# A change to a kernel

A Trainium2 kernel in raw Bass. Each change is traced through the code before it is run; then its result is given, and at the end why.

## The inputs

From the reference program:

~~~python
kernel_name = 'mk_seq_preln_d2_jaxref_r8_7530a3'
~~~

The reference program's inputs, by name, type and shape:

~~~text
L0_attn_h: float32 [4, 1024, 128]
L0_attn_Wqvk: float32 [128, 384]
L0_attn_Wo: float32 [128, 128]
L0_ffn_router_w: float32 [128, 8]
L0_ffn_gate_proj: float32 [8, 128, 352]
L0_ffn_up_proj: float32 [8, 128, 352]
L0_ffn_down_proj: float32 [8, 352, 128]
L1_attn_w_q: float32 [128, 128]
L1_attn_w_k: float32 [128, 32]
L1_attn_w_v: float32 [128, 32]
L1_attn_w_o: float32 [128, 128]
L1_attn_g: float32 [128]
L1_ffn_W1: float32 [128, 512]
L1_ffn_b1: float32 [512]
L1_ffn_quantum_phases: float32 [512]
L1_ffn_quantum_weights_real: float32 [512]
L1_ffn_quantum_weights_imag: float32 [512]
L1_ffn_W2: float32 [512, 128]
L1_ffn_b2: float32 [128]
~~~

## The kernel

This version passes the check below. Parts that the changes do not touch are left out, as marked.

~~~python
from contextlib import ExitStack
import numpy as np
import concourse.bass as bass
from concourse import mybir
F32 = mybir.dt.float32
BF16 = mybir.dt.bfloat16
ALU = mybir.AluOpType
ACT = mybir.ActivationFunctionType
AX = mybir.AxisListType.X
P = 128
B, S, D = 4, 1024, 128
H, HD, KV = 16, 8, 4
T = B * S // P
GT = 4
NG = T // GT
GW = GT * P
# ... lines 17 to 19 left out
FC = F1 // P
LN_EPS = 1e-5
RMS_EPS = float(np.finfo(np.float32).eps)
# ... lines 23 to 25 left out
SPL = 3
CROSS = SPL * SPL * HD
KROWS = CROSS + SPL
SLOTS = 4
PR = 8
HALF = 512
TWO_PI = 2.0 * np.pi
# ... lines 33 to 36 left out
AT_ONE = 1
class Chain:
    def __init__(self, eng, sem, own_wait=False):
        self.eng, self.sem, self.start, self.n, self.own_wait = eng, sem, 0, 0, own_wait
    def done(self, ins):
        self.n += 1
        ins.then_inc(self.sem, 1)
        self.eng.wait_ge(self.sem, self.start + self.n)
        if self.own_wait:
            self.eng.nop(nofuse=True)
    def loop(self, turn, each):
        self.first = self.start + self.n
        self.start, self.n = self.first + turn * each, 0
    def end_loop(self, turns, each):
        assert self.n == each, (self.n, each)
        self.start, self.n = self.first + turns * each, 0
# ... lines 53 to 94 left out
def build(nc, h_in, Wqvk, Wo0, router_w, gate_proj, up_proj, down_proj, w_q, w_k, w_v, w_o, g_rms,
          W1, b1, phases, w_real, w_imag, W2, b2, rope, out):
    q_parts = [nc.dram_tensor(f"q_parts{l}", (SPL, P, B * S), BF16, kind="Internal").ap() for l in range(2)]
    k_parts = [nc.dram_tensor(f"k_parts{l}", (SPL, r, B * S), BF16, kind="Internal").ap()
               for l, r in enumerate((P, KV * HD))]
    x_dram = h_in.rearrange("b (t p) d -> p (b t) d", p=P)
    out_dram = out.rearrange("b (t p) d -> p (b t) d", p=P)
    with ExitStack() as ctx:
        def sb(name, shape, dt=F32):
            return ctx.enter_context(nc.sbuf_tensor(name, shape, dt))
        def sem(name):
            return ctx.enter_context(nc.semaphore(name))
        x = sb("x", [P, T, D])
        attn = sb("attn", [P, T, D])
        v1 = sb("v1", [P, T, H * (HD + 1)])
        Q = sb("Q", [P, SLOTS, 4, S], BF16)
        K = sb("K", [P, SLOTS, 4, S], BF16)
        V = sb("V", [P, SLOTS, 8, 4 * (HD + 1)])
        probs = sb("probs", [P, PR, HALF])
# ... lines 114 to 119 left out
        spare = Q[:, :, :, :].rearrange("p s j n -> p (s j n)").bitcast(F32)
# ... lines 121 to 130 left out
        wqvk = sb("wqvk", [P, 3 * D])
        wo0 = sb("wo0", [P, D])
        wr = sb("wr", [P, E])
        wg = sb("wg", [P, E, F0])
        wu = sb("wu", [P, E, F0])
        wd = sb("wd", [P, len(FCH), E, D])
        wq1 = sb("wq1", [P, D])
        wk1 = sb("wk1", [P, KV * HD])
        wv1 = sb("wv1", [P, KV * HD])
        wo1 = sb("wo1", [P, D])
        gcol = sb("gcol", [P, 1])
        w1 = sb("w1", [P, F1])
        w2 = sb("w2", [P, FC, D])
        b1c = sb("b1c", [P, FC])
        th = sb("th", [P, FC])
        wrl = sb("wrl", [P, FC])
# ... lines 147 to 157 stand in the diff
        hT = sb("hT", [P, GW])
# ... lines 159 to 166 stand in the diff
        rb = sb("rb", [P, GT, E])
        rc = sb("rc", [P, GT, E])
        r1 = sb("r1", [P, GT])
        r2 = sb("r2", [P, GT])
        cmp1 = sb("cmp1", [P, GT, E, E])
        cmp2 = sb("cmp2", [P, GT, E, E])
        tc1 = sb("tc1", [P, FC])
        tc2 = sb("tc2", [P, FC])
        thr = sb("thr", [P, FC])
        thc = sb("thc", [P, FC])
        sin_th = sb("sin_th", [P, FC])
        cos_th = sb("cos_th", [P, FC])
        coef = sb("coef", [P, FC])
        argb = sb("argb", [P, FC])
        y = sb("y", [P, GT, D])
        ps = ctx.enter_context(nc.psum_tensor("ps", [P, 8, 512], F32))
# ... lines 183 to 198 stand in the diff
                "logits", "shifted", "exped", "weights")}
        moe = {n: sem("moe_" + n) for n in ("gate", "up", "silu", "mul", "down", "acc")}
        ff = {n: sem("ff_" + n) for n in
              ("attn_staged", "a_turned", "a_ready", "wo_out", "added", "stats", "rstd", "normed", "turned", "h_ready",
# ... lines 203 to 209 stand in the diff
            (w1[:, :], W1), (w2[:, :, :], W2.rearrange("(c p) d -> p c d", p=P)), (b1c[:, :], b1),
# ... lines 211 to 237 stand in the diff
                        heads = heads[:, 4 * q:4 * q + 4, :] if l == 0 else heads[:, q:H:KV, :]
                        for r in range(SPL):
                            row = (a * SPL + r) * HD
                            sp.dma_start(Q[row:row + HD, q, :, :], heads).then_inc(loaded[l][q], 16)
                            keys = k_parts[l][r, :, bass.ts(b, S)].rearrange("(h i) n -> i h n", i=HD)
                            keys = keys[:, 4 * q:4 * q + 4, :] if l == 0 else keys[:, q:q + 1, :]
                            sp.dma_start(K[row:row + HD, q, 0:keys.shape[1], :], keys).then_inc(loaded[l][q], 16)
                    w = (HD + 1) * (4 if l == 0 else 1)
                    sp.dma_start(V[:, q, :, 0:w], v1[:, bass.ts(b, 8), w * q:w * q + w]).then_inc(loaded[l][q], 16)
                def negmax_rows(q, g):
                    sp.wait_ge(sl["negmaxT_ready"], g + 1)
                    for c in range(SPL):
                        sp.dma_start(Q[CROSS + c:CROSS + c + 1, q, :, :].rearrange("c j (i n) -> c (j i) n", n=P),
                                     negmaxT[32 * c:32 * c + 32, :]).then_inc(sl["negmax_rows"], 16)
                sp.wait_ge(consts, 6)
                sp.wait_ge(sl["v_taken"], NG + AT_ONE)
                for q in range(3):
                    load(0, q)
                negmax_rows(0, 0)
                def batch(b, final):
                    for q in range(4):
                        g = 4 * b + q
                        if q == 0 or not final:
                            sp.wait_ge(sl["o_turned"], 2 * g + AT_ONE)
                            load(b if q == 0 else b + 1, (q + 3) % 4)
                        if q < 3 or not final:
                            negmax_rows((q + 1) % 4, g + 1)
                with sp.Fori(0, B - 1) as b:
                    batch(b, False)
                batch(B - 1, True)
            with sp.Fori(0, NG) as u:
                sp.wait_ge(ff["y_ready"], u + 1 + AT_ONE)
                sp.dma_start(out_dram[:, bass.ts(u, GT), :], y[:, :, :]).then_inc(ff["stored"], 16)
            sp.wait_ge(ff["stored"], 16 * NG + AT_ONE)
        @block.gpsimd
        def _(pool):
            own = Chain(pool, pool_own, own_wait=True)
            own.done(pool.memset(ident[:, :], 0.0))
            own.done(pool.memset(identb[:, :], 0.0))
# ... lines 277 to 282 stand in the diff
            pool.affine_select(out=causal[:, :], in_=causal[:, :], compare_op=ALU.is_ge, fill=MASKED, base=0,
# ... lines 284 to 317 stand in the diff
                own.done(pool.tensor_scalar(turns[:, c, :], arg[:, c, :], 1.0, ROUND, ALU.mult, ALU.add))
                pool.tensor_scalar(turns[:, c, :], turns[:, c, :], -ROUND, 1.0,
                                   ALU.add, ALU.mult).then_inc(ff["turns"], 1)
            def add_b2(u):
                pool.wait_ge(ff["stored"], 16 * u + AT_ONE)
                pool.tensor_tensor(y[:, :, :], x[:, bass.ts(u, GT), :],
                                   b2r[:, :].unsqueeze(1).broadcast_to([P, GT, D]), ALU.add)\
                    .then_inc(ff["added"], 1)
            def feed_forward(u, before=True, now=True, following=True, more=True):
                for c in range(FC):
                    if now:
                        turn_counts(u, c)
                    if c == 2 and more:
# ... lines 331 to 336 left out
            with pool.Fori(0, NG - 3) as v:
                own.loop(v, 1 + FC)
                feed_forward(v + 1)
            own.end_loop(NG - 3, 1 + FC)
            feed_forward(NG - 2, more=False)
            feed_forward(NG - 1, following=False, more=False)
            feed_forward(NG, now=False, following=False, more=False)
        @block.tensor
        def _(pe):
            def turn(src, bank, done):
                for k in range(GT):
                    last = pe.transpose(ps[:, bank, k * P:(k + 1) * P], src[:, k, :], ident[:, :])
# ... lines 349 to 372 stand in the diff
                rows = HD + 1
                def pass_a(quad, slot, j, i):
                    n = 32 * quad + 8 * j + i
                    buf = score_a(i % 2)
                    kj = j if l == 0 else 0
                    if not isinstance(n, int) or n >= 2:
                        pe.wait_ge(sl["max_done"], n - 1)
                    w = hd.keys(i)
                    for c in range(0, w, 512):
                        e = min(c + 512, w)
                        diag = hd.causal and e == w
                        last = pe.matmul(buf[:, c:e], Q[0:CROSS, slot, j, i * P:(i + 1) * P],
                                         K[0:CROSS, slot, kj, c:e], start=True, stop=not diag)
                        if diag:
                            last = pe.matmul(buf[:, w - P:w], identb[:, :], causal[:, :],
                                             start=False, stop=True)
                    last.then_inc(sl["scores"], 1)
                def pass_b(g, q, m, j):
# ... lines 391 to 396 left out
                    last = pe.matmul(ps[:, 4 + j % 2, c:HALF], K[0:KROWS, q, kj, t * P:(t + 1) * P],
                                     Q[0:KROWS, q, j, h * HALF + c:(h + 1) * HALF], start=True, stop=not diag)
                    if diag:
                        last = pe.matmul(ps[:, 4 + j % 2, c:c + P], causal[:, :], identb[:, :],
                                         start=False, stop=True)
                    last.then_inc(sl["scoresT"], 1)
                def pv(g, q, m):
# ... lines 404 to 407 left out
                    for j in range(4):
# ... lines 409 to 411 left out
                        last = pe.matmul(ps[32 * j:32 * j + rows, PV_BANK, c:HALF],
# ... lines 413 to 422 left out
                def out_turn(g, h, turned_max):
# ... lines 424 to 426 left out
                    for k in range(4):
                        last = pe.transpose(ps[:, MISC, k * P:(k + 1) * P], oT[:, k * P:(k + 1) * P], ident[:, :])
# ... lines 429 to 463 left out
            def prepare(u, stage):
# ... lines 465 to 468 left out
                elif stage == 1:
                    pe.wait_ge(pre["a_ready"], u + 1)
                    pe.wait_ge(pre["weights"], u)
                    for k in range(GT):
                        last = pe.matmul(ps[:, 7, k * D:(k + 1) * D], aT[:, k * P:(k + 1) * P], wo0[:, :],
# ... lines 474 to 478 left out
                else:
                    pe.wait_ge(pre["h_ready"], u + 1)
                    for k in range(GT):
                        last = pe.matmul(ps[:, 7, k * E:(k + 1) * E], hT[:, k * P:(k + 1) * P], wr[:, :],
# ... lines 483 to 495 left out
            def down(u, e):
# ... lines 497 to 499 left out
                for k in range(GT):
                    for c, (f, w) in enumerate(FCH):
                        last = pe.matmul(ps[:, 4 + e % 2, k * D:(k + 1) * D],
# ... lines 503 to 513 left out
            def ff_prepare(u, stage):
# ... lines 515 to 517 left out
                elif stage == 1:
                    pe.wait_ge(ff["a_ready"], u + 1)
                    for k in range(GT):
                        pe.matmul(ps[:, 1, k * D:(k + 1) * D], aT[:, k * P:(k + 1) * P], wo1[:, :],
                                  start=True, stop=False)
                        last = pe.matmul(ps[:, 1, k * D:(k + 1) * D], aT[:, k * P:(k + 1) * P], ident[:, :],
# ... lines 524 to 535 left out
            def ff_out(u, c):
                pe.wait_ge(ff["relu"], FC * u + c + 1)
                if c == 0:
                    pe.wait_ge(ff["y_ready"], u + AT_ONE)
                for k in range(GT):
                    last = pe.matmul(ps[:, 6, k * D:(k + 1) * D], act1[:, c, k * P:(k + 1) * P], w2[:, c, :],
                                     start=(c == 0 and k == 0), stop=(c == FC - 1), skip_group_check=True)
                last.then_inc(ff["y_out"], 1)
            def feed_forward(u, before=True, now=True, following=True, more=True):
# ... lines 545 to 549 left out
                if more:
# ... lines 551 to 554 left out
                    ff_hidden(u, 2)
                if more:
                    ff_prepare(u + 2, 1)
                if now:
                    ff_hidden(u, 3)
                if before:
                    ff_out(u - 1, 2)
# ... lines 562 to 571 stand in the diff
                experts(u, True)
            experts(NG - 1, False)
            project(1)
            attention(1)
            for stage in range(3):
                ff_prepare(0, stage)
            for stage in range(2):
                ff_prepare(1, stage)
            feed_forward(0, before=False)
            with pe.Fori(0, NG - 3) as v:
                feed_forward(v + 1)
            feed_forward(NG - 2, more=False)
            feed_forward(NG - 1, following=False, more=False)
# ... lines 585 to 622 stand in the diff
                def negmax_copy(g):
                    act.wait_ge(sl["negmaxT_psum"], g + 1)
                    if not isinstance(g, int) or g > 0:
                        act.wait_ge(sl["negmax_rows"], 16 * SPL * g)
                    act.activation(negmaxT[:, :], ps[0:SPL * 32, MISC, 0:P // 2].bitcast(BF16),
                                   ACT.Copy).then_inc(sl["negmaxT_ready"], 1)
                negmax_copy(0)
                def batch(b, final):
                    for q in range(4):
                        g = 4 * b + q
                        for ev in hd.events:
                            if ev[0] == "B":
# ... lines 635 to 640 left out
                                act.activation(probs[:, (4 * m + j) % PR, c:HALF], ps[:, 4 + j % 2, c:HALF],
                                               ACT.Exp, scale=SCALE).then_inc(sl["exp_done"], 1)
                            elif ev[0] == "OC":
                                act.wait_ge(sl["pv_done"], G * g + hd.last_of_half[ev[1]] + 3)
                                act.activation(oT[:, :], ps[:, PV_BANK, :], ACT.Copy)\
                                    .then_inc(sl["o_copied"], 1)
# ... lines 647 to 651 left out
            def prepare(u, stage):
                if stage == 0:
                    act.wait_ge(pre["a_turned"], u + 1)
                    act.activation(aT[:, :], ps[:, 6, :], ACT.Copy).then_inc(pre["a_ready"], 1)
                elif stage == 2:
                    act.wait_ge(pre["turned"], u + 1)
                    act.wait_ge(pre["logits"], u)
                    act.activation(hT[:, :], ps[:, 6, :], ACT.Copy)
                    act.activation(hT_all[:, bass.ts(u, GW)], ps[:, 6, :], ACT.Copy).then_inc(pre["h_ready"], 1)
# ... lines 661 to 663 left out
            def experts(u, more):
                for e in range(E):
                    for c, (f, w) in enumerate(FCH):
                        n = 3 * (E * u + e) + c
                        par = (3 * e + c) % 2
                        act.wait_ge(moe["gate"], n + 1)
                        act.wait_ge(moe["mul"], n + 1)
# ... lines 671 to 677 stand in the diff
            with act.Fori(0, NG - 1) as u:
                experts(u, True)
            experts(NG - 1, False)
            project(1)
            attention(1)
            def ff_prepare(u, stage):
                if stage == 0:
                    act.wait_ge(ff["a_turned"], u + 1 + AT_ONE)
                    act.activation(aT[:, :], ps[:, 0, :], ACT.Copy).then_inc(ff["a_ready"], 1)
                else:
                    act.wait_ge(ff["turned"], u + 1)
                    act.activation(hT_all[:, bass.ts(u, GW)], ps[:, 7, :], ACT.Copy).then_inc(ff["h_ready"], 1)
            def hidden(u, c):
# ... lines 691 to 693 left out
                act.activation(arg[:, c, :], ps[:, 2 + c, :], ACT.Identity, bias=argb[:, c:c + 1],
                               scale=0.1 / TWO_PI).then_inc(ff["arg"], 1)
                act.activation(hid[:, c, :], ps[:, 2 + c, :], ACT.Identity, bias=b1c[:, c:c + 1])\
                    .then_inc(ff["hid"], 1)
            def sines(u, c):
                act.wait_ge(ff["reduced"], FC * u + c + 1)
                act.activation(arg[:, c, :], arg[:, c, :], ACT.Sin, scale=2.0 * PI_IN).then_inc(ff["sine"], 1)
# ... lines 701 to 724 left out
            with act.Fori(0, NG - 3) as v:
                feed_forward(v + 1)
            feed_forward(NG - 2, more=False)
            feed_forward(NG - 1, following=False, more=False)
            feed_forward(NG, now=False, following=False, more=False)
        @block.vector
# ... lines 731 to 737 stand in the diff
            def reduce_angle(dst, src):
                own.done(dve.tensor_scalar(tc1[:, :], src, 1.0 / TWO_PI, ROUND, ALU.mult, ALU.add))
                own.done(dve.tensor_scalar(tc1[:, :], tc1[:, :], ROUND, None, ALU.subtract))
# ... lines 741 to 759 stand in the diff
                    last = dve.bn_stats(stats[:, k, :], x[:, u * GT + k, :])
                own.done(last)
                apart(dve)
                for k in range(GT):
                    last = dve.bn_aggr(mv[:, k, :], stats[:, k, :])
                last.then_inc(ready, 1)
            def normalise(u, rstd_ready, dst, done):
                dve.wait_ge(rstd_ready, u + 1)
                for k in range(GT):
                    last = dve.tensor_scalar(dst[:, k, :], x[:, u * GT + k, :], mv[:, k, 0:1], rstd[:, k:k + 1],
                                             ALU.subtract, ALU.mult)
# ... lines 771 to 810 stand in the diff
                    n = 32 * quad + 8 * j + i
                    dve.wait_ge(sl["scores"], n + 1)
                    dve.tensor_reduce(rowmax[:, par, 8 * j + i:8 * j + i + 1], score_a(i % 2)[:, 0:hd.keys(i)],
                                      AX, ALU.max).then_inc(sl["max_done"], 1)
                def negmax_split(g, par):
                    dve.wait_ge(sl["max_done"], 32 * g + 32)
                    if not isinstance(g, int) or g > 0:
                        dve.wait_ge(sl["negmaxT_psum"], g)
                    mx = rowmax[:, par, :]
                    own.done(dve.tensor_scalar(negmax[:, 0, :], mx, -1.0, None, ALU.mult))
                    own.done(dve.scalar_tensor_tensor(negrest[:, :], mx, -1.0, negmax[:, 0, :],
                                                      ALU.mult, ALU.subtract))
                    own.done(dve.tensor_copy(negmax[:, 1, :], negrest[:, :]))
                    dve.tensor_tensor(negmax[:, 2, :], negrest[:, :], negmax[:, 1, :], ALU.subtract)\
                        .then_inc(sl["negmax_ready"], 1)
                def normalise_out(g, b, q, h):
                    dve.wait_ge(sl["o_turned"], 2 * g + h + 1 + AT_ONE)
# ... lines 828 to 832 left out
                    dve.tensor_tensor(dst, o[:, :, :, 0:HD], rden[:, :, :].unsqueeze(3).broadcast_to([P, 4, 4, HD]),
                                      ALU.mult).then_inc(sl["attn_done"], 1)
# ... lines 835 to 854 left out
                per = 4 * (3 + 2)
# ... lines 856 to 860 left out
            def prepare(u, stage):
# ... lines 862 to 870 left out
                elif stage == 3:
# ... lines 872 to 893 left out
                    dve.tensor_tensor(ew[:, bass.ts(u, GT), :], rc[:, :, :], over_e(r2[:, :]), ALU.mult)\
                        .then_inc(pre["weights"], 1)
            def multiply(u, e):
                for c, (f, w) in enumerate(FCH):
                    n = 3 * (E * u + e) + c
                    par = (3 * e + c) % 2
                    if c == 0 and e:
                        dve.wait_ge(moe["down"], E * u + e - 1 + AT_ONE)
                    dve.wait_ge(moe["silu"], n + 3)
                    dve.wait_ge(moe["up"], n + 1)
                    dve.tensor_tensor(acts[0:w, e % 2, c, :], ps[0:w, 2 + par, :], gated[0:w, par, :], ALU.mult)\
                        .then_inc(moe["mul"], 1)
            def accumulate(u, e):
                n = E * u + e
                dve.wait_ge(moe["down"], n + 1 + AT_ONE)
                dve.wait_ge(moe["acc"], n + 2)
                if e == 0:
                    dve.wait_ge(pre["weights"], u + 1)
                for k in range(GT):
                    xs = x[:, u * GT + k, :]
                    last = dve.scalar_tensor_tensor(xs, ps[:, 4 + e % 2, k * D:(k + 1) * D],
                                                    ew[:, u * GT + k, e:e + 1], xs, ALU.mult, ALU.add)
                last.then_inc(moe["acc"], 1)
            def experts(u, more):
                for e in range(E):
                    multiply(u, e)
                    if e:
                        accumulate(u, e - 1)
                    if more and e in (0, 3):
                        prepare(u + 1, e // 2)
# ... lines 924 to 931 stand in the diff
                prepare(0, stage)
            chain = 2 + 11
            with dve.Fori(0, NG - 1) as u:
                own.loop(u, chain)
                experts(u, True)
            own.end_loop(NG - 1, chain)
            experts(NG - 1, False)
            dve.wait_ge(moe["acc"], E * NG + 2)
            project(1)
            attention(1)
            dve.wait_ge(s[1]["attn_done"], 2 * NQ + AT_ONE)
            def ff_prepare(u, stage):
                if stage == 0:
                    dve.wait_ge(ff["a_turned"], u + AT_ONE)
                    dve.tensor_copy(tokens[:, :, :], attn[:, bass.ts(u, GT), :]).then_inc(ff["attn_staged"], 1)
# ... lines 947 to 951 left out
                else:
                    dve.wait_ge(ff["stats"], u + 1)
                    if not isinstance(u, int) or u > 0:
                        dve.wait_ge(ff["turned"], u)
                    normalise(u, ff["rstd"], tokens2, ff["normed"])
            def reduced(u, c):
                dve.wait_ge(ff["turns"], FC * u + c + 1)
                dve.tensor_tensor(arg[:, c, :], arg[:, c, :], turns[:, c, :], ALU.subtract)\
                    .then_inc(ff["reduced"], 1)
# ... lines 961 to 1000 left out
def rope_table():
    i = np.arange(HD)
    theta = np.power(np.float32(10000.0), (-2.0 * (i // 2) / HD).astype(np.float32))
# ... lines 1004 to 1006 left out
    return np.ascontiguousarray(np.tile(factor.T, (H, 1)), dtype=np.float32)
# ... lines 1008 to 1023 left out
~~~

## The check

Each version is built for the chip and then run in the instruction-level simulator with its race detector on. The run must end, and the outputs must be finite and agree with the reference within bounds. A version can fail by a data race, a semaphore race, a deadlock, NaN or inf, wrong values, a read of memory that it has not written, or a refusal by the build. The simulator fills memory that was never written with NaN and refuses most reads of bytes that still belong to an earlier tile. The race detector takes semaphore waits and drains, with what follows from them, as order. Queue order serves between TensorE's matmuls and transposes, except in the row-tile case below; on another engine it does not order a compute instruction's write after an earlier compute instruction's read, whatever the distance. It also counts as data races, when nothing orders them, two engines on one PSUM bank and 32-partition quadrant, reads included; two matmuls from different row tiles of one tiling mode into one bank and quadrant; and two Pool instructions in which different Q7 cores both read or both write the same 16 partitions, the cores being counted from each operand's start partition. A wait on an engine's compute instruction covers its earlier compute instructions. Most reads of SBUF or PSUM bytes last written under another tensor's name are refused, padding included.

## Change 1, to the kernel above

~~~diff
--- before.py
+++ after.py
@@ -147,11 +147,16 @@
         wim = sb("wim", [P, FC])
         b2r = sb("b2r", [P, D])
         ropeT = sb("ropeT", [P, S])
+        stats_all = sb("stats_all", [P, T, 6])
+        mv_all = sb("mv_all", [P, T, 2])
+        rstd_all = sb("rstd_all", [P, T])
+        rtmp_all = sb("rtmp_all", [P, T])
+        rms_all = sb("rms_all", [P, T])
+        power_all = sb("power_all", [P, T])
         stats = sb("stats", [P, GT, 6])
         mv = sb("mv", [P, GT, 2])
         rstd = sb("rstd", [P, GT])
         rtmp = sb("rtmp", [P, GT])
-        rms = sb("rms", [P, GT])
         power = sb("power", [P, GT])
         tokens = sb("tokens", [P, GT, D])
         tokens2 = sb("tokens2", [P, GT, D])
@@ -159,8 +164,8 @@
         aT = sb("aT", [P, GW])
         qk32 = probs[:, 0:2, :]
         rest = probs[:, 2:4, :]
-        parts = probs[:, 4:7, :].rearrange("p a n -> p (a n)").bitcast(BF16)\
-            .rearrange("p (a c n) -> p a c n", a=2, c=SPL)
+        parts = spare[:, B * S:B * S + 2 * SPL * GW].bitcast(BF16)\
+            .rearrange("p (two a c n) -> p two a c n", two=2, a=2, c=SPL)
         ew = sb("ew", [P, T, E])
         lower = sb("lower", [P, E, E])
         ra = sb("ra", [P, GT, E])
@@ -183,16 +188,19 @@
         def score_a(n):
             return ps[:, 2 * n:2 * n + 2, :].rearrange("p b n -> p (b n)")
         PV_BANK, MISC = 6, 7
-        x_in, w_in = sem("x_in"), sem("w_in")
+        x_in = [sem(f"x_in{b}") for b in range(B)]
+        wqvk_in, w_in = sem("wqvk_in"), sem("w_in")
         consts = sem("consts")
         vec, pool_own = sem("vector_own"), sem("gpsimd_own")
-        names = ("normed", "turned", "h_ready", "stats_ready", "rstd_ready", "q_out", "k_out", "v_out", "qk_sb",
-                 "v_taken", "split_done", "parts_written", "scores", "max_done", "negmax_ready", "negmaxT_psum",
+        names = ("normed", "turned", "h_ready", "stats", "stats_ready", "rstd_ready", "q_out", "k_out", "v_out",
+                 "qk_sb", "v_taken", "hi_done", "rest_done", "mid_done", "split_done", "scores", "max_done", "negmax_ready", "negmaxT_psum",
                  "negmaxT_ready", "negmax_rows", "scoresT", "exp_done", "pv_done", "o_copied", "o_turned",
                  "attn_done")
-        from_one = ("h_ready", "v_out", "qk_sb", "v_taken", "split_done", "parts_written", "o_copied", "o_turned",
+        from_one = ("qk_sb", "v_taken", "rest_done", "split_done", "o_copied", "o_turned",
                     "attn_done")
         s = [{n: sem(f"{n}{l}") for n in names} for l in range(2)]
+        for l in range(2):
+            s[l]["parts_written"] = [sem(f"parts_written{l}_{half}") for half in range(2)]
         loaded = [[sem(f"loaded{l}_{k}") for k in range(SLOTS)] for l in range(2)]
         pre = {n: sem("pre_" + n) for n in
                ("attn_staged", "a_turned", "a_ready", "wo_out", "stats", "rstd", "normed", "turned", "h_ready",
@@ -203,7 +211,7 @@
                "hidden", "arg", "hid", "turns", "reduced", "sine", "mixed", "relu", "y_out", "y_ready", "stored")}
         theta = {n: sem("theta_" + n) for n in ("reduced", "sines", "coef")}
         weights = [
-            (wqvk[:, :], Wqvk), (wo0[:, :], Wo0), (wr[:, :], router_w),
+            (wo0[:, :], Wo0), (wr[:, :], router_w),
             (wg[:, :, :], gate_proj.rearrange("e d f -> d e f")), (wu[:, :, :], up_proj.rearrange("e d f -> d e f")),
             *[(wd[0:w, c, :, :], down_proj[:, f:f + w, :].rearrange("e f d -> f e d")) for c, (f, w) in enumerate(FCH)],
             (wq1[:, :], w_q), (wk1[:, :], w_k), (wv1[:, :], w_v), (wo1[:, :], w_o), (gcol[:, :], g_rms),
@@ -211,27 +219,33 @@
             (th[:, :], phases), (wrl[:, :], w_real), (wim[:, :], w_imag),
             (b2r[:, :], b2.rearrange("(a d) -> a d", a=1).broadcast_to([P, D])), (ropeT[:, :], rope),
         ]
-        starting = [s[l][n] for l in range(2) for n in from_one] + [moe["down"]] + \
+        starting = [s[l][n] for l in range(2) for n in from_one] + [n for l in range(2) for n in s[l]["parts_written"]] + \
+            [moe["down"]] + \
             [ff[n] for n in ("arg", "y_ready", "a_turned", "stored")]
         block = ctx.enter_context(nc.Block())
         def apart(eng):
             eng.nop(nofuse=True)
         @block.sync
         def _(sp):
-            sp.dma_start(x[:, :, :], x_dram).then_inc(x_in, 16)
+            for b in range(B):
+                tiles = slice(b * (T // B), (b + 1) * (T // B))
+                sp.dma_start(x[:, tiles, :], x_dram[:, tiles, :]).then_inc(x_in[b], 16)
             for semaphore in starting:
                 sp.sem_inc(semaphore, 1)
             sp.sem_inc(ff["y_out"], FC)
             for l in range(2):
                 sl = s[l]
                 rows_k = P if l == 0 else KV * HD
-                with sp.Fori(0, NG) as u:
-                    sp.wait_ge(sl["split_done"], 2 * u + 2 + AT_ONE)
-                    sp.dma_start(q_parts[l][:, :, bass.ts(u, GW)].rearrange("c p n -> p c n"),
-                                 parts[:, 0, :, :]).then_inc(sl["parts_written"], 16)
-                    sp.dma_start(k_parts[l][:, :, bass.ts(u, GW)].rearrange("c p n -> p c n"),
-                                 parts[0:rows_k, 1, :, :]).then_inc(sl["parts_written"], 16)
-                sp.wait_ge(sl["parts_written"], 32 * NG + AT_ONE)
+                with sp.Fori(0, NG // 2) as v:
+                    for half in range(2):
+                        u = 2 * v + half
+                        sp.wait_ge(sl["split_done"], 2 * u + 2 + AT_ONE)
+                        sp.dma_start(q_parts[l][:, :, bass.ts(u, GW)].rearrange("c p n -> p c n"),
+                                     parts[:, half, 0, :, :]).then_inc(sl["parts_written"][half], 16)
+                        sp.dma_start(k_parts[l][:, :, bass.ts(u, GW)].rearrange("c p n -> p c n"),
+                                     parts[0:rows_k, half, 1, :, :]).then_inc(sl["parts_written"][half], 16)
+                for half in range(2):
+                    sp.wait_ge(sl["parts_written"][half], 32 * (NG // 2) + AT_ONE)
                 def load(b, q):
                     for a in range(SPL):
                         heads = q_parts[l][a, :, bass.ts(b, S)].rearrange("(h i) n -> i h n", i=HD)
@@ -277,6 +291,7 @@
             own.done(pool.memset(causal[:, :], 0.0))
             own.done(pool.memset(lower[:, :, :], 0.0))
             own.done(pool.memset(power[:, :], -0.5))
+            own.done(pool.memset(power_all[:, :], -0.5))
             for m in (ident, identb):
                 pool.affine_select(out=m[:, :], in_=m[:, :], compare_op=ALU.not_equal, fill=1.0, base=0,
                                    pattern=[[-1, P]], channel_multiplier=1).then_inc(consts, 1)
@@ -284,34 +299,41 @@
                                pattern=[[-1, P]], channel_multiplier=1).then_inc(consts, 1)
             pool.affine_select(out=lower[:, :, :], in_=lower[:, :, :], compare_op=ALU.is_ge, fill=1.0, base=0,
                                pattern=[[-1, E], [1, E]], channel_multiplier=0).then_inc(consts, 1)
-            own.done(pool.memset(v1[:, :, :], 1.0))
-            pool.memset(K[64:96, :, :, :], 1.0).then_inc(consts, 1)
-            def inverse(ready, done, u, with_rms=False):
+            pool.memset(v1[:, :, :], 1.0).then_inc(consts, 1)
+            pool.wait_ge(consts, 5)
+            apart(pool)
+            def inverse(ready, done, u):
                 pool.wait_ge(ready, u + 1)
                 apart(pool)
-                if not with_rms:
-                    own.done(pool.tensor_scalar(rtmp[:, :], mv[:, :, 1], LN_EPS, 1.0, ALU.add, ALU.mult))
-                    pool.tensor_tensor(rstd[:, :], rtmp[:, :], power[:, :], ALU.pow).then_inc(done, 1)
+                own.done(pool.tensor_scalar(rtmp[:, :], mv[:, :, 1], LN_EPS, 1.0, ALU.add, ALU.mult))
+                pool.tensor_tensor(rstd[:, :], rtmp[:, :], power[:, :], ALU.pow).then_inc(done, 1)
+            def inverse_all(l):
+                pool.wait_ge(s[l]["stats_ready"], 1)
+                apart(pool)
+                var = mv_all[:, :, 1]
+                own.done(pool.tensor_scalar(rtmp_all[:, :], var, LN_EPS, 1.0, ALU.add, ALU.mult))
+                if l == 0:
+                    pool.tensor_tensor(rstd_all[:, :], rtmp_all[:, :], power_all[:, :], ALU.pow)\
+                        .then_inc(s[l]["rstd_ready"], 1)
                     return
-                own.done(pool.tensor_scalar(rtmp[:, :], mv[:, :, 1], LN_EPS, 1.0, ALU.add, ALU.mult))
-                own.done(pool.tensor_tensor(rms[:, :], rtmp[:, :], power[:, :], ALU.pow))
-                own.done(pool.tensor_tensor(rtmp[:, :], mv[:, :, 1], rms[:, :], ALU.mult))
-                own.done(pool.tensor_tensor(rtmp[:, :], rtmp[:, :], rms[:, :], ALU.mult))
-                own.done(pool.tensor_scalar(rtmp[:, :], rtmp[:, :], RMS_EPS, 1.0, ALU.add, ALU.mult))
-                own.done(pool.tensor_tensor(rtmp[:, :], rtmp[:, :], power[:, :], ALU.pow))
-                pool.tensor_tensor(rstd[:, :], rms[:, :], rtmp[:, :], ALU.mult).then_inc(done, 1)
-            with pool.Fori(0, NG) as u:
-                own.loop(u, 1)
-                inverse(s[0]["stats_ready"], s[0]["rstd_ready"], u)
-            own.end_loop(NG, 1)
+                own.done(pool.tensor_tensor(rms_all[:, :], rtmp_all[:, :], power_all[:, :], ALU.pow))
+                own.done(pool.tensor_tensor(rtmp_all[:, :], var, rms_all[:, :], ALU.mult))
+                own.done(pool.tensor_tensor(rtmp_all[:, :], rtmp_all[:, :], rms_all[:, :], ALU.mult))
+                own.done(pool.tensor_scalar(rtmp_all[:, :], rtmp_all[:, :], RMS_EPS, 1.0, ALU.add, ALU.mult))
+                own.done(pool.tensor_tensor(rtmp_all[:, :], rtmp_all[:, :], power_all[:, :], ALU.pow))
+                pool.tensor_tensor(rstd_all[:, :], rms_all[:, :], rtmp_all[:, :], ALU.mult)\
+                    .then_inc(s[l]["rstd_ready"], 1)
+            inverse_all(0)
+            pool.wait_ge(s[0]["rstd_ready"], 1)
+            apart(pool)
+            pool.memset(K[64:96, :, :, :], 1.0).then_inc(consts, 1)
+            pool.wait_ge(consts, 6)
+            apart(pool)
             with pool.Fori(0, NG) as u:
                 own.loop(u, 1)
                 inverse(pre["stats"], pre["rstd"], u)
             own.end_loop(NG, 1)
-            with pool.Fori(0, NG) as u:
-                own.loop(u, 6)
-                inverse(s[1]["stats_ready"], s[1]["rstd_ready"], u, True)
-            own.end_loop(NG, 6)
+            inverse_all(1)
             def turn_counts(u, c):
                 pool.wait_ge(ff["arg"], FC * u + c + 1 + AT_ONE)
                 apart(pool)
@@ -349,24 +371,35 @@
                 last.then_inc(done, 1)
             def project(l):
                 sl = s[l]
-                with pe.Fori(0, NG) as u:
+                if l == 0:
+                    wq, wv, wk = (wqvk[:, n * D:(n + 1) * D] for n in range(3))
+                    rk, wd_v = P, D
+                else:
+                    wq, wk, wv, rk, wd_v = wq1[:, :], wk1[:, :], wv1[:, :], KV * HD, KV * HD
+                read = sl["rest_done"] if l == 0 else sl["qk_sb"]
+                def turned(u, half):
                     pe.wait_ge(sl["normed"], u + 1)
-                    pe.wait_ge(sl["h_ready"], u + AT_ONE)
-                    turn(tokens, 0, sl["turned"])
-                    pe.wait_ge(sl["h_ready"], u + 1 + AT_ONE)
-                    pe.wait_ge(sl["qk_sb"], 2 * u + AT_ONE)
-                    pe.wait_ge(sl["v_taken"], u + AT_ONE)
-                    if l == 0:
-                        wq, wv, wk = (wqvk[:, n * D:(n + 1) * D] for n in range(3))
-                        rk, wd_v = P, D
-                    else:
-                        wq, wk, wv, rk, wd_v = wq1[:, :], wk1[:, :], wv1[:, :], KV * HD, KV * HD
-                    pe.matmul(ps[:, 1, :], wq, hT[:, :], start=True, stop=True).then_inc(sl["q_out"], 1)
-                    pe.matmul(ps[0:rk, 2, :], wk, hT[:, :], start=True, stop=True).then_inc(sl["k_out"], 1)
+                    turn(tokens, 4 * half, sl["turned"])
+                def projected(u, half):
+                    h, bank = (hT, aT)[half], 4 * half
+                    pe.wait_ge(sl["h_ready"], u + 1)
+                    if not isinstance(u, int) or u >= 2:
+                        pe.wait_ge(read, 2 * u - 2 + AT_ONE)
+                        pe.wait_ge(sl["v_taken"], u - 1 + AT_ONE)
+                    pe.matmul(ps[:, bank + 1, :], wq, h[:, :], start=True, stop=True).then_inc(sl["q_out"], 1)
+                    pe.matmul(ps[0:rk, bank + 2, :], wk, h[:, :], start=True, stop=True).then_inc(sl["k_out"], 1)
                     for k in range(GT):
-                        last = pe.matmul(ps[:, 3, k * wd_v:(k + 1) * wd_v], hT[:, k * P:(k + 1) * P], wv,
+                        last = pe.matmul(ps[:, bank + 3, k * wd_v:(k + 1) * wd_v], h[:, k * P:(k + 1) * P], wv,
                                          start=True, stop=True)
                     last.then_inc(sl["v_out"], 1)
+                turned(0, 0)
+                turned(1, 1)
+                projected(0, 0)
+                with pe.Fori(0, NG // 2 - 1) as v:
+                    for half in range(2):
+                        turned(2 * v + half + 2, half)
+                        projected(2 * v + half + 1, 1 - half)
+                projected(NG - 1, 1)
             def attention(l):
                 sl, hd = s[l], LAYERS[l]
                 G, nB = hd.G, 4 * hd.G
@@ -562,10 +595,11 @@
                     ff_out(u - 1, 3)
                 if now:
                     ff_out(u, 0)
-            pe.wait_ge(consts, 6)
-            pe.wait_ge(w_in, 16 * len(weights))
+            pe.wait_ge(consts, 5)
+            pe.wait_ge(wqvk_in, 16)
             project(0)
             attention(0)
+            pe.wait_ge(w_in, 16 * len(weights))
             for stage in range(4):
                 prepare(0, stage)
             with pe.Fori(0, NG - 1) as u:
@@ -585,38 +619,57 @@
             feed_forward(NG, now=False, following=False, more=False)
         @block.scalar
         def _(act):
+            act.dma_start(wqvk[:, :], Wqvk).then_inc(wqvk_in, 16)
             for dst, src in weights:
                 act.dma_start(dst, src).then_inc(w_in, 16)
             act.sem_inc(moe["silu"], 2)
             for l in range(2):
                 act.sem_inc(s[l]["exp_done"], 2)
-            act.wait_ge(consts, 6)
-            act.wait_ge(w_in, 16 * len(weights))
-            act.wait_ge(theta["reduced"], 1)
-            act.activation(sin_th[:, :], thr[:, :], ACT.Sin).then_inc(theta["sines"], 1)
-            act.activation(cos_th[:, :], thc[:, :], ACT.Sin).then_inc(theta["sines"], 1)
             def project(l):
                 sl = s[l]
-                with act.Fori(0, NG) as u:
+                nh = H if l == 0 else KV
+                rows = (P, P if l == 0 else KV * HD)
+                def input_of(u, half):
+                    h = (hT, aT)[half]
                     act.wait_ge(sl["turned"], u + 1)
-                    act.wait_ge(sl["v_out"], u + AT_ONE)
+                    if not isinstance(u, int) or u >= 2:
+                        act.wait_ge(sl["v_out"], u - 1)
                     if l == 0:
-                        act.activation(hT[:, :], ps[:, 0, :], ACT.Copy).then_inc(sl["h_ready"], 1)
+                        act.activation(h[:, :], ps[:, 4 * half, :], ACT.Copy).then_inc(sl["h_ready"], 1)
                     else:
-                        act.activation(hT[:, :], ps[:, 0, :], ACT.Copy, scale=gcol[:, 0:1])\
+                        act.activation(h[:, :], ps[:, 4 * half, :], ACT.Copy, scale=gcol[:, 0:1])\
                             .then_inc(sl["h_ready"], 1)
-                    if l == 0:
-                        act.wait_ge(sl["split_done"], 2 * u + AT_ONE)
-                        act.wait_ge(sl["q_out"], u + 1)
-                        act.activation(qk32[:, 0, :], ps[:, 1, :], ACT.Copy).then_inc(sl["qk_sb"], 1)
-                        act.wait_ge(sl["k_out"], u + 1)
-                        act.activation(qk32[:, 1, :], ps[:, 2, :], ACT.Copy).then_inc(sl["qk_sb"], 1)
-                    nh = H if l == 0 else KV
-                    act.wait_ge(sl["v_out"], u + 1 + AT_ONE)
+                def body(v, half, more):
+                    u = 2 * v + half
+                    act.wait_ge(sl["parts_written"][half], 32 * v + AT_ONE)
+                    for n in range(2):
+                        r = rows[n]
+                        if l == 0:
+                            act.wait_ge(sl[("q_out", "k_out")[n]], u + 1)
+                            src = ps[0:r, 4 * half + 1 + n, :]
+                        else:
+                            act.wait_ge(sl["qk_sb"], 2 * u + n + 1 + AT_ONE)
+                            src = qk32[0:r, n, :]
+                        act.activation(parts[0:r, half, n, 0, :], src, ACT.Copy).then_inc(sl["hi_done"], 1)
+                    if more:
+                        input_of(u + 2, half)
+                    act.wait_ge(sl["v_out"], u + 1)
                     act.activation(v1[:, bass.ts(u, GT), 0:nh * (HD + 1)]
                                    .rearrange("p t (h i) -> p t h i", i=HD + 1)[:, :, :, 0:HD],
-                                   ps[:, 3, 0:GT * nh * HD].rearrange("p (t h i) -> p t h i", t=GT, i=HD),
+                                   ps[:, 4 * half + 3, 0:GT * nh * HD].rearrange("p (t h i) -> p t h i", t=GT, i=HD),
                                    ACT.Copy).then_inc(sl["v_taken"], 1)
+                    for n in range(2):
+                        r = rows[n]
+                        act.wait_ge(sl["rest_done"], 2 * u + n + 1 + AT_ONE)
+                        act.activation(parts[0:r, half, n, 1, :], rest[0:r, n, :], ACT.Copy)\
+                            .then_inc(sl["mid_done"], 1)
+                for half in range(2):
+                    input_of(half, half)
+                with act.Fori(0, NG // 2 - 1) as v:
+                    for half in range(2):
+                        body(v, half, True)
+                for half in range(2):
+                    body(NG // 2 - 1, half, False)
             def attention(l):
                 sl, hd = s[l], LAYERS[l]
                 G, nB = hd.G, 4 * hd.G
@@ -671,7 +724,11 @@
                         act.activation(gated[0:w, par, :], ps[0:w, par, :], ACT.Silu).then_inc(moe["silu"], 1)
                     if more and e in (1, 5, 7):
                         prepare(u + 1, e // 2)
+            act.wait_ge(consts, 5)
             project(0)
+            act.wait_ge(theta["reduced"], 1)
+            act.activation(sin_th[:, :], thr[:, :], ACT.Sin).then_inc(theta["sines"], 1)
+            act.activation(cos_th[:, :], thc[:, :], ACT.Sin).then_inc(theta["sines"], 1)
             attention(0)
             for stage in range(4):
                 prepare(0, stage)
@@ -731,7 +788,6 @@
         def _(dve):
             own = Chain(dve, vec)
             dve.sem_inc(moe["mul"], 2)
-            dve.memset(ps[:, PV_BANK, :], 0.0).then_inc(consts, 1)
             dve.sem_inc(moe["acc"], 2)
             for l in range(2):
                 dve.sem_inc(s[l]["pv_done"], 2)
@@ -741,19 +797,19 @@
                 own.done(dve.scalar_tensor_tensor(tc2[:, :], tc1[:, :], -C1, src, ALU.mult, ALU.add))
                 own.done(dve.scalar_tensor_tensor(tc2[:, :], tc1[:, :], -C2, tc2[:, :], ALU.mult, ALU.add))
                 own.done(dve.tensor_scalar(dst, tc2[:, :], PI_IN, -PI_IN, ALU.min, ALU.max))
-            dve.wait_ge(w_in, 16 * len(weights))
-            reduce_angle(thr[:, :], th[:, :])
-            own.done(dve.tensor_scalar(thc[:, :], thr[:, :], float(np.pi / 2), None, ALU.add))
-            own.done(dve.scalar_tensor_tensor(argb[:, :], b1c[:, :], 0.1, thr[:, :], ALU.mult, ALU.add))
-            own.done(dve.tensor_scalar(argb[:, :], argb[:, :], 1.0 / TWO_PI, None, ALU.mult))
-            reduce_angle(thc[:, :], thc[:, :])
-            dve.tensor_copy(thc[:, :], thc[:, :]).then_inc(theta["reduced"], 1)
-            dve.wait_ge(theta["sines"], 2)
-            own.done(dve.tensor_tensor(cos_th[:, :], cos_th[:, :], wrl[:, :], ALU.mult))
-            own.done(dve.tensor_tensor(sin_th[:, :], sin_th[:, :], wim[:, :], ALU.mult))
-            own.done(dve.tensor_tensor(cos_th[:, :], cos_th[:, :], sin_th[:, :], ALU.add))
-            own.done(dve.scalar_tensor_tensor(coef[:, :], cos_th[:, :], 0.1, wim[:, :], ALU.mult, ALU.mult))
-            CH_STATS = 4
+            def phases_terms():
+                dve.wait_ge(w_in, 16 * len(weights))
+                reduce_angle(thr[:, :], th[:, :])
+                own.done(dve.tensor_scalar(thc[:, :], thr[:, :], float(np.pi / 2), None, ALU.add))
+                own.done(dve.scalar_tensor_tensor(argb[:, :], b1c[:, :], 0.1, thr[:, :], ALU.mult, ALU.add))
+                own.done(dve.tensor_scalar(argb[:, :], argb[:, :], 1.0 / TWO_PI, None, ALU.mult))
+                reduce_angle(thc[:, :], thc[:, :])
+                dve.tensor_copy(thc[:, :], thc[:, :]).then_inc(theta["reduced"], 1)
+                dve.wait_ge(theta["sines"], 2)
+                own.done(dve.tensor_tensor(cos_th[:, :], cos_th[:, :], wrl[:, :], ALU.mult))
+                own.done(dve.tensor_tensor(sin_th[:, :], sin_th[:, :], wim[:, :], ALU.mult))
+                own.done(dve.tensor_tensor(cos_th[:, :], cos_th[:, :], sin_th[:, :], ALU.add))
+                own.done(dve.scalar_tensor_tensor(coef[:, :], cos_th[:, :], 0.1, wim[:, :], ALU.mult, ALU.mult))
             def statistics(u, ready):
                 apart(dve)
                 for k in range(GT):
@@ -771,40 +827,56 @@
                 last.then_inc(done, 1)
             def project(l):
                 sl = s[l]
+                rows = (P, P if l == 0 else KV * HD)
+                for b in range(B):
+                    if l == 0:
+                        dve.wait_ge(x_in[b], 16)
+                        apart(dve)
+                    with dve.Fori(0, T // B) as t:
+                        dve.bn_stats(stats_all[:, t + b * (T // B), :], x[:, t + b * (T // B), :])\
+                            .then_inc(sl["stats"], 1)
+                dve.wait_ge(sl["stats"], T)
+                apart(dve)
+                for t in range(T):
+                    last = dve.bn_aggr(mv_all[:, t, :], stats_all[:, t, :])
+                last.then_inc(sl["stats_ready"], 1)
                 def norm(u):
-                    statistics(u, sl["stats_ready"])
-                    dve.wait_ge(sl["stats_ready"], u + 1)
-                    dve.wait_ge(sl["turned"], u)
-                    normalise(u, sl["rstd_ready"], tokens, sl["normed"])
-                def split(u, half):
-                    rows = (P, P if l == 0 else KV * HD)
+                    if not isinstance(u, int) or u > 0:
+                        dve.wait_ge(sl["turned"], u)
+                    for k in range(GT):
+                        last = dve.tensor_scalar(tokens[:, k, :], x[:, u * GT + k, :], mv_all[:, u * GT + k, 0:1],
+                                                 rstd_all[:, bass.ds(u * GT + k, 1)], ALU.subtract, ALU.mult)
+                    last.then_inc(sl["normed"], 1)
+                def body(u, half, more):
+                    src = [ps[0:rows[n], 4 * half + 1 + n, :] for n in range(2)]
                     if l == 1:
                         for n, out_sem in enumerate(("q_out", "k_out")):
                             dve.wait_ge(sl[out_sem], u + 1)
-                            r = rows[n]
-                            dve.wait_ge(sl["split_done"], 2 * u + AT_ONE)
-                            dve.tensor_tensor(qk32[0:r, n, :], ps[0:r, 1 + n, :], ropeT[0:r, half * GW:(half + 1) * GW], ALU.mult)\
-                                .then_inc(sl["qk_sb"], 1)
-                    dve.wait_ge(sl["parts_written"], 32 * u + AT_ONE)
+                            dve.wait_ge(sl["rest_done"], 2 * u + AT_ONE)
+                            dve.tensor_tensor(qk32[0:rows[n], n, :], src[n], ropeT[0:rows[n], half * GW:(half + 1) * GW],
+                                              ALU.mult).then_inc(sl["qk_sb"], 1)
+                            src[n] = qk32[0:rows[n], n, :]
+                        if more:
+                            norm(u + 2)
+                    dve.wait_ge(sl["split_done"], 2 * u + AT_ONE)
                     for n in range(2):
-                        r = rows[n]
-                        dve.wait_ge(sl["qk_sb"], 2 * u + n + 1 + AT_ONE)
-                        a, z, pt = qk32[0:r, n, :], rest[0:r, n, :], parts[0:r, n]
-                        own.done(dve.tensor_copy(pt[:, 0, :], a))
-                        own.done(dve.tensor_tensor(z, a, pt[:, 0, :], ALU.subtract))
-                        own.done(dve.tensor_copy(pt[:, 1, :], z))
-                        dve.tensor_tensor(pt[:, 2, :], z, pt[:, 1, :], ALU.subtract).then_inc(sl["split_done"], 1)
+                        dve.wait_ge(sl["hi_done"], 2 * u + n + 1)
+                        dve.tensor_tensor(rest[0:rows[n], n, :], src[n], parts[0:rows[n], half, n, 0, :], ALU.subtract)\
+                            .then_inc(sl["rest_done"], 1)
+                    if l == 0 and more:
+                        norm(u + 2)
+                    for n in range(2):
+                        dve.wait_ge(sl["mid_done"], 2 * u + n + 1)
+                        dve.tensor_tensor(parts[0:rows[n], half, n, 2, :], rest[0:rows[n], n, :],
+                                          parts[0:rows[n], half, n, 1, :], ALU.subtract).then_inc(sl["split_done"], 1)
+                dve.wait_ge(sl["rstd_ready"], 1)
                 norm(0)
-                per = 2 * 7
+                norm(1)
                 with dve.Fori(0, NG // 2 - 1) as v:
-                    own.loop(v, per)
                     for half in range(2):
-                        norm(2 * v + half + 1)
-                        split(2 * v + half, half)
-                own.end_loop(NG // 2 - 1, per)
-                norm(NG - 1)
-                split(NG - 2, 0)
-                split(NG - 1, 1)
+                        body(2 * v + half, half, True)
+                for half in range(2):
+                    body(NG - 2 + half, half, False)
             def attention(l):
                 sl, hd = s[l], LAYERS[l]
                 def row_max(quad, j, i, par):
@@ -924,8 +996,8 @@
                 accumulate(u, E - 1)
                 if more:
                     prepare(u + 1, 3)
-            dve.wait_ge(x_in, 16)
             project(0)
+            phases_terms()
             attention(0)
             dve.wait_ge(s[0]["attn_done"], 2 * NQ + AT_ONE)
             for stage in range(4):
~~~

### Trace

**Step 1, hunks in order.**
- Allocation: adds `stats_all`, `mv_all`, `rstd_all`, `rtmp_all`, `rms_all`, `power_all`, and drops `rms`.
- `parts` moves from `probs[4:7]` to `spare`, a view of `Q`, with two halves.
- Semaphores: `x_in` becomes four, `wqvk_in` is new, `hi_done`/`rest_done`/`mid_done`/`stats` are new, `parts_written` is per half, and `from_one` loses `h_ready` and `v_out`.
- `wqvk` leaves `weights`.
- Sync: x is loaded in four DMAs, and the parts stores alternate halves.
- Pool: `power_all` memset, `v1` memset counted in `consts`, `inverse_all`, K memset later.
- PE: `project` uses banks 0-3 and 4-7 with hT/aT, and `w_in` is awaited after attention(0).
- Scalar: the wqvk DMA, a new `project`, theta sines after it.
- Vector: PV_BANK memset removed, `phases_terms` after project(0), new statistics and split.

**Step 2, shapes of `parts`.** Q holds 4*4*1024 bf16 = 8192 fp32 words per partition. The slice is 4096 to 4096+2*3*512 = 7168, in range. As bf16 it is 6144 elements = 2*2*3*512. The bytes stay under the name Q. Other aliases of `spare` are left out. Growth is 768+256+4*128-16 = 1520 bytes; no total can be formed.

**Step 3, `consts`.** Pool gives two affine_selects (ident, identb), causal, lower and v1, which is 5; K makes 6. The vector memset's increment is gone, so 5 means exactly the Pool five. The K memset follows Pool's waits on 5 and on `rstd_ready`, so the sixth cannot stand in for one of the five. `sp.wait_ge(consts, 6)` still precedes loads. K[64:96] starts at partition 64, so its cores differ from those of the neighbours; `wait_ge(rstd_ready, 1)` stands before it and `wait_ge(consts, 6)` after it.

**Step 4, removed PV memset.** Does `act.activation(oT[:, :], ps[:, PV_BANK, :])` read unwritten PSUM between rows 32j+9 and 32j+31? Project(0) with half=1 has bank=4, and `ps[0:rk, bank + 2, :]` with rk=128 writes all of bank 6, 512 columns, under the same tensor. Those values are finite. The accumulate bits are now set, but from the second group on the PV matmuls met set bits before as well; the start flags stand in left-out lines. NaN does not arise from this removal.

**Step 5, weights waits.** PE project(0) needs only wqvk, which `wqvk_in` 16 covers. Scalar no longer waits on `w_in`, yet later reads gcol and b1c. It waits `theta["reduced"]` ≥ 1, which vector raises after `dve.wait_ge(w_in, 16 * len(weights))`; this carries the order. Theta cycle: scalar finishes project(0) before waiting, and vector runs `phases_terms` after its own project(0), so there is no cycle.

**Step 6, statistics.** Each x_in[b] reaches 16 from one DMA. Thirty-two bn_stats raise `stats` to 32, awaited before bn_aggr. The last bn_aggr raises `stats_ready`; Pool computes and raises `rstd_ready` once; vector waits 1 before norm(0). For layer 1, the x writes are covered by `dve.wait_ge(moe["acc"], E * NG + 2)`. The rewrite of stats_all follows layer 0's `rstd_ready`, and the rewrite of rstd_all follows layer 1's `stats_ready`, later than every old norm. Pool's chain counts: one per turn in the pre loop, straight-line elsewhere, matching `own.loop(u, 1)`.

**Step 7, PE order, NG=8.** T0, T1, P0, then v=0: T2, P1, T3, P2; v=2: T6, P5, T7, P6; then P7. T2 overwrites bank 0 after P0's `h_ready` ≥ 1; T3 overwrites bank 4 after P1's ≥ 2. P2 waits `rest_done` ≥ 3 (one start plus two of group 0) and `v_taken` ≥ 2. In layer 0 `rest_done` follows `hi_done`, so both readers of banks 1 and 2 are finished. P1 as a register value waits 1 and 1, which the starting increments give. Layer 1 uses `qk_sb` ≥ 3: only vector reads those banks.

**Step 8, possible deadlock.** T2 needs norm(2), which vector issues after rest(0). Rest(0) needs hi(0), which needs P0, already issued ahead of T2. Scalar's input_of(2) needs T2, and its mid(0) needs rest(0). Body 1 needs P1, behind T2 only. T3 needs norm(3) after rest(1), which needs hi(1) and P1. In layer 1, norm(2) comes after the rope product of group 0, needing only P0. The last bodies call no norm, and norm(7) comes at u=5. The pipeline drains.

**Step 9, SBUF reuse.** hT for u+2 is written after `v_out` ≥ u+1, PE's last read of group u. Tokens: norm(u) waits `turned` ≥ u. `rest` is rewritten after vector waited mid_done 2u+2 of the previous group and `split_done` 2u+1. `qk32` in layer 1 is rewritten after `rest_done` 2u+1; scalar's read is covered by the hi_done wait before rest. Parts half 0 at v=1 waits 33 = 1+32, both DMAs of v=0 in full; the next pair cannot start before that wait, since `split_done` depends on it. No partial DMA count can satisfy it.

**Step 10, starting increments.** Could `rest_done` reach 2 without the starting one? Vector's first rest follows `split_done` ≥ 1, and sync raises rest_done before split_done. `v_taken` follows parts_written ≥ 1, raised after all `from_one`. `qk_sb` follows rest_done ≥ 1, raised after qk_sb. Order is fixed.

**Step 11, bank pairs.** During hi n=1 scalar reads bank 4h+2 while vector reads 4h+1; the v copy reads 4h+3 and input_of reads 4h. These are different banks. PE's writes meanwhile go to the other half or to a bank already released.

**Step 12, parts against attention.** Q loads follow `parts_written` ≥ 129 for both halves. Attention's PE work depends on those loads, which also follow v_taken 9 and split_done. In layer 1 scalar writes parts after `qk_sb`, which comes after vector's MoE wait; PE's old reads are finished. `rest` and `qk32` in probs are released to exp through the same chain.

**Step 13, weighing.** No fault appears in the printed lines. The riskiest access is the full-bank read of bank 6 without the memset, closed by the 128-row K projection into `bank + 2`. Next is `parts` inside Q, closed by the two parts_written waits. What remains is left-out aliases and the space total. The forecast is a pass.

Verdict before the run: it passes the check (chance of passing: 85 in 100).

### Result

The version passed the check.

## Why change 1 passed

A near version failed with a data race:

~~~text
RaceCondition: Serialization hazard (Pool instruction with Q7 core 0 writing SBUF partitions 64-79 then Pool instruction with Q7 core 4 writing SBUF partitions 64-79): the earlier instruction is Pool instruction #17 and engine Pool is only synchronized with Pool instructions through #16 when the current instruction issues; two Q7 cores both reading, or both writing, the same 16 SBUF partitions at the same time can corrupt data and hang the Pool engine (seen on trn2 hardware). Make the Pool engine wait for the earlier instruction's completion before it issues the current one.
Earlier instruction:
[cut]
~~~

From that version to this one (the hunks that bear on the fault; 6 others are left out):

~~~diff
--- before.py
+++ after.py
@@ -262,5 +264,5 @@
                         sp.dma_start(Q[CROSS + c:CROSS + c + 1, q, :, :].rearrange("c j (i n) -> c (j i) n", n=P),
                                      negmaxT[32 * c:32 * c + 32, :]).then_inc(sl["negmax_rows"], 16)
-                sp.wait_ge(consts, 5)
+                sp.wait_ge(consts, 6)
                 sp.wait_ge(sl["v_taken"], NG + AT_ONE)
                 for q in range(3):
@@ -298,6 +300,7 @@
             pool.affine_select(out=lower[:, :, :], in_=lower[:, :, :], compare_op=ALU.is_ge, fill=1.0, base=0,
                                pattern=[[-1, E], [1, E]], channel_multiplier=0).then_inc(consts, 1)
-            own.done(pool.memset(v1[:, :, :], 1.0))
-            pool.memset(K[64:96, :, :, :], 1.0).then_inc(consts, 1)
+            pool.memset(v1[:, :, :], 1.0).then_inc(consts, 1)
+            pool.wait_ge(consts, 5)
+            apart(pool)
             def inverse(ready, done, u):
                 pool.wait_ge(ready, u + 1)
@@ -322,4 +325,9 @@
                     .then_inc(s[l]["rstd_ready"], 1)
             inverse_all(0)
+            pool.wait_ge(s[0]["rstd_ready"], 1)
+            apart(pool)
+            pool.memset(K[64:96, :, :, :], 1.0).then_inc(consts, 1)
+            pool.wait_ge(consts, 6)
+            apart(pool)
             with pool.Fori(0, NG) as u:
                 own.loop(u, 1)
~~~

The easiest place to break is the memset of `K[64:96, :, :, :]`. Its operand starts at partition 64, so core 0 writes partitions 64-79, while in a full-height Pool instruction core 4 writes them. The message states the deciding rule: Pool must wait for the earlier completion. The Trainium skill's GPSIMD page agrees that consecutive Pool instructions are no barrier between cores.

In the near version that memset only raised `consts`. Next came `inverse_all(0)`, whose `pool.wait_ge(s[l]["stats_ready"], 1)` proves nothing about it. The earlier instruction is the K memset, the only printed Pool write whose operand starts at partition 64. The later one is not named; the next full-height Pool write in the printed code is the `tensor_scalar` into `rtmp_all`.

The original kernel had the same unwaited memset, but scalar waited for `consts` 6 before `theta["sines"]`, and vector waited for the sines before its first `stats_ready`. The change moves the phase work behind `project(0)`, which removes that chain.

Now `pool.wait_ge(s[0]["rstd_ready"], 1)` precedes the memset and `pool.wait_ge(consts, 6)` with `apart(pool)` follows it. `consts` can reach 6 only through it, because five earlier increments are already awaited. Sync waits for 6 too, so the loads into K follow the memset.

On a chip. No chip run of this version is shown, and a pass in the simulator leaves that open.

The trace in hindsight. The forecast was right. Step 3 decided it: it saw that the cores differ and quoted the waits on both sides of the K memset, though step 13 ranked bank 6 as riskiest. Step 6 is false in "straight-line elsewhere": Pool's feed-forward loop also chains, with `own.loop(v, 1 + FC)`. The other printed counts recompute: 1520 bytes, waits of 33 and 129, `rest_done` 3. Step 4's words on earlier set bits rest on left-out matmul flags; steps 2 and 12 leave unseen aliases of `spare`. The pass settles the space total and, for the simulator, the missing PV memset and the pipeline's progress.

To carry over. When setup work moves later, list the waits it gave other engines indirectly; a Pool write starting at a nonzero partition needs, between it and full-height Pool writes, an explicit drain of Pool or a wait on Pool that covers its completion, directly or through other engines as in the original kernel.
